# A change to a kernel

A Trainium2 kernel in Tile for eight cores. Each change is traced through the code before it is run; then its result is given, and at the end why.

## The inputs

From the reference program:

~~~python
kernel_name = 'mk_decoder_preln_d1_seqx_r4_003765'
~~~

The reference program's inputs, by name, type and shape, before any split over the cores:

~~~text
x: bfloat16 [4, 1024, 256]
ctx_2048: bfloat16 [4, 64, 512]
L0_attn_w_qkva: bfloat16 [256, 768]
L0_attn_gamma: bfloat16 [256]
L0_xattn_Wq: bfloat16 [256, 1024]
L0_xattn_Wkv: bfloat16 [512, 2048]
L0_xattn_null_kv: bfloat16 [2, 64]
L0_xattn_Wout: bfloat16 [1024, 256]
L0_xattn_ln_scale: bfloat16 [256]
L0_xattn_ln_bias: bfloat16 [256]
L0_ffn_w_gate: bfloat16 [1024, 256]
L0_ffn_w_up: bfloat16 [1024, 256]
L0_ffn_w_down: bfloat16 [256, 1024]
~~~

## The kernel

This version passes the check below. Parts that the changes do not touch are left out, as marked.

~~~python
import concourse.bass as bass
import concourse.tile as tile
from concourse import mybir
from concourse.libnrt import PhysicalAddress, get_dma_mask_from_physical, logical_to_physical_core_id
ALU = mybir.AluOpType
ACTF = mybir.ActivationFunctionType
AX = mybir.AxisListType
ET = mybir.EngineType
BF = mybir.dt.bfloat16
F32 = mybir.dt.float32
F16 = mybir.dt.float16
ALL = ("core_a", "core_b", "hbm")
MAGIC = 12582912.0
def input_shard_spec():
    return {
        "x": (("core_a", "core_b"), None, None),
        "L0_xattn_Wq": (None, ALL),
        "L0_xattn_Wout": (ALL, None),
        "L0_ffn_w_gate": (ALL, None),
        "L0_ffn_w_up": (ALL, None),
        "L0_ffn_w_down": (None, ALL),
    }
def _peers(arm):
    base = arm.logical - arm.logical % 8
    def to(rank):
        ph = logical_to_physical_core_id(base + rank, arm.pa.node_id)
        pa = PhysicalAddress.from_phys(ph, node_id=arm.pa.node_id)
        mask = get_dma_mask_from_physical(arm.pa.phys, ph)
        return dict(pid=pa.pnc, routing_id=pa.rid, dma_engine_mask=mask)
    def frm(rank):
        ph = logical_to_physical_core_id(base + rank, arm.pa.node_id)
        return bin(get_dma_mask_from_physical(ph, arm.pa.phys)).count("1")
    return arm.logical % 8, to, frm
SIM_SAFE = 75.0
Q4_FLOOR = 1e-5 * (1e-5 ** 0.5)
def kernel(tc, ins, outs):
    nc = tc.nc
    V, S, G, T = nc.vector, nc.scalar, nc.gpsimd, nc.tensor
    x = ins["x"]
    def AP(k):
        t = ins[k]
        return t[tuple(slice(None) for _ in t.shape)]
    out = outs[0]
    GROUP = [list(range(8))]
# ... lines 45 to 48 left out
    ):
        def big(name, dt=F32, shape=None):
            return pp.tile(shape or [128, 1024], dt, name=name, tag="big", bufs=2)
        def sm(name, dt=F32, shape=None):
            return pp.tile(shape or [128, 512], dt, name=name, tag="sm", bufs=4)
        def ct(name, shape, dt):
            return cp.tile(shape, dt, name=name)
        xt = ct("xt", [128, 8, 256], BF)
        xsrc = x[0].rearrange("(t p) d -> p t d", p=128)
        nc.sync.dma_start(out=xt[:, 0:4], in_=xsrc[:, 0:4])
        S.dma_start(out=xt[:, 4:8], in_=xsrc[:, 4:8])
        ctx = ct("ctx", [128, 2, 512], BF)
        nc.sync.dma_start(out=ctx[:], in_=AP("ctx_2048").rearrange("(b2 b) k c -> (b k) b2 c", b=2))
        wq = ct("wq", [128, 2, 128], BF)
        nc.sync.dma_start(out=wq[:], in_=AP("L0_xattn_Wq").rearrange("(c p) n -> p c n", p=128))
        pid = nc.sync.partition_id()
        half = pid % 2
        wqkva = ct("wqkva", [128, 2, 3, 128], BF)
        wsrc = AP("L0_attn_w_qkva").rearrange("(c p) (g n) -> p c g n", p=128, g=3)
        for c in range(2):
            nc.sync.dma_start(out=wqkva[:, c], in_=wsrc[:, c, :, bass.ds(half * 128, 128)])
        wkv = ct("wkv", [128, 4, 2, 128], BF)
        kvsrc = AP("L0_xattn_Wkv").rearrange("(c p) (g n) -> p c g n", p=128, g=2)
        for g in range(2):
            nc.sync.dma_start(out=wkv[:, :, g, :], in_=kvsrc[:, :, g, bass.ds(pid * 128, 128)])
        gam = ct("gam", [128, 2], BF)
        nc.sync.dma_start(out=gam[:], in_=AP("L0_attn_gamma").rearrange("(c p) -> p c", p=128))
        wo = ct("wo", [128, 256], BF)
        nc.sync.dma_start(out=wo[:], in_=AP("L0_xattn_Wout"))
        nkv = ct("nkv", [128, 2], BF)
        nsrc = AP("L0_xattn_null_kv").rearrange("g d -> d g")
        for h2 in range(2):
            nc.sync.dma_start(out=nkv[h2 * 64:h2 * 64 + 64], in_=nsrc)
# ... lines 82 to 97 left out
        onesb = ct("onesb", [128, 128], BF)
        V.memset(onesb[:], 1.0)
        ident = ct("ident", [128, 128], BF)
        G.affine_select(out=ident[:], in_=onesb[:], pattern=[[-1, 128]], compare_op=ALU.is_equal, fill=0.0, base=0, channel_multiplier=1)
# ... lines 102 to 105 left out
        wst = ct("wst", [128, 4], F32)
        m1536 = ct("m1536", [128, 1], F32)
# ... lines 108 to 114 left out
        nkb = ct("nkb", [128, 2, 2], BF)
# ... lines 116 to 118 left out
        idenh = ct("idenh", [128, 128], F16)
# ... lines 120 to 122 left out
        for R in range(8):
            G.memset(hsel[0:64, R, 2 * R:2 * R + 1], 1.0)
            G.memset(hsel[64:128, R, 2 * R + 1:2 * R + 2], 1.0)
        esel = ct("esel", [16, 8, 128], BF)
        def warm(n):
            pwm = big("pwm", F32, [128, 512])
            for _ in range(n):
                T.matmul(pwm[:], lhsT=wrm[:, 0:128], rhs=wrm[:], start=True, stop=True)
        yT = ct("yT", [128, 2, 512], BF)
        av = ct("av", [128, 8, 520], BF)
        wsg = ct("wsg", [128, 8, 4], F32)
        fw = ct("fw", [128, 8, 768], BF)
        fin = ct("fin", [128, 4, 8, 256], BF)
        with tc.collective(
            replica_groups=GROUP,
            shared_outs=[yT[:], av[:], wsg[:], fw[:], fin[:]],
            sems=8,
        ) as cc:
            s_y, s_av, s_ws, s_fw, *s_fin = cc.sems
            mv1 = ct("mv1", [128, 8, 2], F32)
            r1 = ct("r1", [128, 8], F32)
            xnT = ct("xnT", [128, 2, 2, 512], BF)
            a_s = ct("a_sig", [128, 2, 512], F32)
            sc = ct("scan", [128, 2, 512], F32)
# ... lines 147 to 150 left out
            wom = ct("wom", [128, 1], F32)
            woc = ct("woc", [128, 256], BF)
            wqT = ct("wqT", [128, 2, 128], BF)
            snd = ct("snd", [128, 4, 2, 520], BF)
            tv = ct("tv", [128, 8], F32)
            def stat1(t):
                st = wp.tile([128, 6], F32, name="st1", bufs=4)
                V.bn_stats(st[:], xt[:, t])
                V.bn_aggr(mv1[:, t], st[:])
            def tvar(hf):
                h_ = slice(4 * hf, 4 * hf + 4)
                V.tensor_scalar(tv[:, h_], mv1[:, h_, 1], 1e-5, 1e-24 / 256.0, ALU.add, ALU.mult)
                V.tensor_tensor(tv[:, h_], tv[:, h_], mv1[:, h_, 1], ALU.max)
            def norm1(hf):
                px = sm("px", BF, [128, 2, 512])
                for t in range(4):
                    xn = wp.tile([128, 256], BF, name="xn", bufs=8)
                    tt = hf * 4 + t
                    V.tensor_scalar(xn[:], xt[:, tt], mv1[:, tt, 0:1], r1[:, tt:tt + 1], ALU.subtract, ALU.mult)
                    for c in range(2):
                        T.transpose(px[:, c, t * 128:(t + 1) * 128], xn[:, c * 128:(c + 1) * 128], ident[:])
                return px
            def evac1(hf, px):
                V.tensor_scalar(xnT[:, hf, 0], px[:, 0], gamf[:, 0:1], None, ALU.mult)
                S.mul(xnT[:, hf, 1], px[:, 1], gamf[:, 1:2])
            def proj(hf, g):
                d = sm("pqkv%d" % g)
                for c in range(2):
                    T.matmul(d[:], lhsT=wqkva[:, c, g], rhs=xnT[:, hf, c], start=(c == 0), stop=(c == 1))
                return d
            ALLE = {ET.PE, ET.Activation, ET.DVE, ET.Pool}
            with tc.manual_schedule(engines=ALLE):
                warm(10)
                sts = [wp.tile([128, 6], F32, name="st1", bufs=6) for _ in range(6)]
                for t in range(4):
                    V.bn_stats(sts[t][:], xt[:, t])
                for t in range(4):
                    V.bn_aggr(mv1[:, t], sts[t][:])
                s67 = ct("s67", [128, 2], F32)
                q67 = ct("q67", [128, 2], F32)
                n67 = ct("n67", [128, 2], F32)
                jx = ct("jx", [128, 256], BF)
                for i in range(2):
                    S.activation(jx[:], xt[:, 6 + i], ACTF.Identity, accum_out=s67[:, i:i + 1])
                S.mul(n67[:], s67[:], -1.0 / 256.0)
                S.mul(mv1[:, 6:8, 0], s67[:], 1.0 / 256.0)
                for i in range(2):
                    S.activation(jx[:], xt[:, 6 + i], ACTF.Square, bias=n67[:, i:i + 1], accum_out=q67[:, i:i + 1])
                S.mul(mv1[:, 6:8, 1], q67[:], 1.0 / 256.0)
                for t in (4, 5):
                    V.bn_stats(sts[t][:], xt[:, t])
                for t in (4, 5):
                    V.bn_aggr(mv1[:, t], sts[t][:])
                V.tensor_scalar(tv[:], mv1[:, :, 1], 1e-5, 1e-24 / 256.0, ALU.add, ALU.mult)
                V.tensor_tensor(tv[:], tv[:], mv1[:, :, 1], ALU.max)
                lv = ct("lv1", [128, 8], F32)
                S.activation(lv[:], tv[:], ACTF.Ln)
# ... lines 208 to 212 left out
                for c in range(4):
                    for b2 in range(2):
                        T.transpose(pc[:, c, b2 * 128:(b2 + 1) * 128], ctx[:, b2, c * 128:(c + 1) * 128], ident[:])
                S.copy(wqT[:], pw[:])
                S.activation(jx[:], wo[:], ACTF.Copy, accum_out=wos[:])
                S.preload_act_table_set("sigmoid_and_others")
                V.tensor_copy(ctxT[:], pc[:])
                G.tensor_scalar(wom[:], wos[:], -1.0 / 256.0, None, ALU.mult)
                G.tensor_scalar(woc[:], wo[:], wom[:], None, ALU.add)
                for h2 in range(2):
                    ps_ = slice(h2 * 64, h2 * 64 + 64)
                    G.tensor_scalar(nkb[ps_, 0, h2:h2 + 1], nkv[ps_, 0:1], 0.125, None, ALU.mult)
                    G.tensor_copy(nkb[ps_, 1, h2:h2 + 1], nkv[ps_, 1:2])
                warm(2)
                pk = big("pk", F32, [128, 2, 256])
                def kvmm(g):
                    for c in range(4):
                        T.matmul(pk[:, g], lhsT=wkv[:, c, g], rhs=ctxT[:, c], start=(c == 0), stop=(c == 3))
                def kvev(g, dst, scl):
                    for h2 in range(2):
                        ps_ = slice(h2 * 64, h2 * 64 + 64)
                        S.activation(dst[ps_, :, h2, :], pk[ps_, g].rearrange("p (b k) -> p b k", b=4), ACTF.Copy, scale=scl)
                pxs = [sm("px", BF, [128, 2, 512]) for _ in range(2)]
                def xn1(tt):
                    hf, t = tt // 4, tt % 4
                    xn = wp.tile([128, 256], BF, name="xn", bufs=8)
                    V.tensor_scalar(xn[:], xt[:, tt], mv1[:, tt, 0:1], r1[:, tt:tt + 1], ALU.subtract, ALU.mult)
                    for c in range(2):
                        T.transpose(pxs[hf][:, c, t * 128:(t + 1) * 128], xn[:, c * 128:(c + 1) * 128], ident[:])
                kvmm(0)
                for tt in range(4):
                    xn1(tt)
                kvmm(1)
                xn1(4)
                V.tensor_tensor(xnT[:, 0], pxs[0][:], gam[:].unsqueeze(2).to_broadcast([128, 2, 512]), ALU.mult)
                kvev(0, kb, 0.125)
                a0 = proj(0, 2)
                S.activation(a_s[:, 0], a0[:], ACTF.Sigmoid)
                kv0 = proj(0, 1)
                for tt in range(5, 8):
                    xn1(tt)
                V.tensor_tensor(xnT[:, 1], pxs[1][:], gam[:].unsqueeze(2).to_broadcast([128, 2, 512]), ALU.mult)
                V.tensor_tensor_scan(sc[:, 0], a_s[:, 0], kv0[:], 0.0, ALU.mult, ALU.add)
                a1 = proj(1, 2)
                S.activation(a_s[:, 1], a1[:], ACTF.Sigmoid)
                kvev(1, vb, 1.0)
                q0 = proj(0, 0)
# ... lines 260 to 291 left out
                for g in range(2):
                    for i in range(4):
                        T.transpose(pes[g][:, i], hsel[:, g * 4 + i], ident[:])
                    V.tensor_copy(esel[:, g * 4:g * 4 + 4], pes[g][:])
                cc.wait_inc(s_y, n_y.pop(), acquire=[yT[:]])
                warm(2)
                wfj = ct("wfj", [128, 256], BF)
                for m in range(3):
                    S.activation(wfj[:], wf[:, m], ACTF.Abs, accum_out=wsum[:, m:m + 1])
                sqA = ct("sqA", [128, 2, 4, 128], BF)
                S.activation(sqA[:], snd[:, :, 0, 0:256].rearrange("p b (c j) -> p c b j", c=2), ACTF.Square)
                sqN = ct("sqN", [128, 2, 2], BF)
                S.activation(sqN[:].rearrange("p c h -> p (c h)"), snd[:, 0, 0, 512:516], ACTF.Square)
                S.preload_act_table_set("natural_log_exp_and_others")
                x2 = ct("x2", [128, 4, 256], F32)
                x2b = ct("x2b", [128, 4, 256], F32)
                mv2 = ct("mv2", [128, 4, 2], F32)
                r2 = ct("r2", [128, 4], F32)
                x2T = ct("x2T", [128, 2, 512], BF)
                def norm2(u):
                    px2 = sm("px2", BF, [128, 2, 256])
                    for i in range(2):
                        t = 2 * u + i
                        x2n = wp.tile([128, 256], BF, name="x2n")
                        V.tensor_scalar(x2n[:], x2[:, t], mv2[:, t, 0:1], r2[:, t:t + 1], ALU.subtract, ALU.mult)
                        for c in range(2):
                            T.transpose(px2[:, c, i * 128:(i + 1) * 128], x2n[:, c * 128:(c + 1) * 128], ident[:])
                    S.copy(x2T[:, :, u * 256:(u + 1) * 256], px2[:])
                def sums():
                    wsp = sm("wsp", F32, [128, 4])
                    T.matmul(wsp[:], lhsT=ones[:], rhs=wsum[:], start=True, stop=True)
                    pnrm = big("pnrm", F32, [128, 1024])
                    for c in range(2):
                        T.matmul(pnrm[:, 0:512], lhsT=onesb[:], rhs=sqA[:, c].rearrange("p b j -> p (b j)"), start=(c == 0), stop=(c == 1))
                    for c in range(2):
                        T.matmul(pnrm[:, 512:514], lhsT=onesb[:], rhs=sqN[:, c], start=(c == 0), stop=(c == 1))
                    V.tensor_copy(wst[:, 0:3], wsp[:, 0:3])
                    V.tensor_reduce(wst[:, 3:4], pnrm[:, 0:514], axis=AX.X, op=ALU.max)
                    return cc.remote_dma_broadcast_einops(wsg[:], wst[:], remote_sem=s_ws, repeat="R p f -> S p R f")
                pys = []
                for u in range(2):
                    py = sm("py", BF, [128, 2, 256])
                    pys.append(py)
                    for i in range(2):
# ... lines 336 to 339 left out
                lvs = [wp.tile([128, 2], F32, name="lv2") for _ in range(2)]
                def stats2(u):
                    s2s = [wp.tile([128, 6], F32, name="st2") for _ in range(2)]
                    for i in range(2):
                        V.bn_stats(s2s[i][:], x2[:, 2 * u + i])
                    for i in range(2):
                        V.bn_aggr(mv2[:, 2 * u + i], s2s[i][:])
                    us = slice(2 * u, 2 * u + 2)
                    S.activation(lvs[u][:], mv2[:, us, 1], ACTF.Ln, bias=eps5[:])
                    S.activation(r2[:, us], lvs[u][:], ACTF.Exp, scale=-0.5)
                V.tensor_tensor(x2[:, 0:2], pys[0][:], xo[:, 0:2], ALU.add)
                stats2(0)
                V.tensor_tensor(x2[:, 2:4], pys[1][:], xo[:, 2:4], ALU.add)
                norm2(0)
                stats2(1)
                n_ws = sums()
                norm2(1)
                for t in range(4):
                    G.tensor_tensor(x2b[:, t], x2[:, t], lnbb[:], ALU.add)
                cc.wait_inc(s_av, n_av, acquire=[av[:]])
                cc.wait_inc(s_ws, n_ws, acquire=[wsg[:]])
                anul = ct("anul", [128, 2, 16], BF)
                for c in range(2):
                    V.tensor_copy(anul[:, c].rearrange("p (r n) -> p r n", r=8), av[:, :, 512 + 2 * c:514 + 2 * c])
                nsel = ct("nsel", [128, 2, 16], BF)
                for o in range(2):
                    V.tensor_copy(nsel[:, o].rearrange("p (r n) -> p r n", r=8), av[:, :, 516 + 2 * o:518 + 2 * o])
                nbad = ct("nbad", [128, 1], F32)
                V.tensor_reduce(nbad[:], wsg[:, :, 3:4].rearrange("p r f -> p f r"), axis=AX.X, op=ALU.max)
                wmean = ct("wmean", [128, 3], F32)
                V.tensor_reduce(wmean[:], wsg[:, :, 0:3].rearrange("p r f -> p f r"), axis=AX.X, op=ALU.add)
                bad = ct("bad", [128, 1], mybir.dt.int32)
                V.tensor_scalar(bad[:], nbad[:], (SIM_SAFE / 16.0) ** 2, None, ALU.is_gt)
                V.tensor_scalar(wmean[:], wmean[:], 1.0 / 262144.0, 1e-5, ALU.mult, ALU.max)
                wsc = ct("wsc", [128, 3], F32)
# ... lines 375 to 377 left out
                for m in range(3):
                    V.tensor_scalar(th[:, m], wf[:, m], wsc[:, m:m + 1], 1536.0, ALU.mult, ALU.add)
                V.tensor_scalar(th[:], th[:], -1536.0, 1.0, ALU.add, ALU.min)
                V.tensor_scalar(tb[:], th[:], -1.0, None, ALU.max)
                P = ct("P", [128, 8, 512], BF)
                Pn = ct("Pn", [16, 512], BF)
                vwn = ct("vwn", [16, 256], BF)
                H = [slice(0, 256), slice(256, 512)]
                for u in range(2):
                    for R4 in range(2):
                        pst = big("pst", F32, [128, 4, 256])
                        for i in range(4):
                            R = R4 * 4 + i
                            for c in range(2):
                                T.matmul(pst[:, i], lhsT=av[:, R, c * 128:(c + 1) * 128], rhs=x2T[:, c, H[u]], start=(c == 0), stop=(c == 1))
                        S.activation(P[:, R4 * 4:R4 * 4 + 4, H[u]], pst[:], ACTF.Exp)
                    pnt = sm("pnt", F32, [16, 256])
                    for c in range(2):
                        T.matmul(pnt[:], lhsT=anul[:, c], rhs=x2T[:, c, H[u]], start=(c == 0), stop=(c == 1))
                    S.activation(Pn[:, H[u]], pnt[:], ACTF.Exp)
                pvn = sm("pvn", BF, [16, 256])
                for o in range(2):
                    T.transpose(pvn[:, o * 128:(o + 1) * 128], nsel[:, o], ident[:])
                V.tensor_copy(vwn[:], pvn[:])
                with tc.If(nc.values_load(bad[0:1, 0:1], engines=[ET.PE, ET.DVE, ET.Activation], min_val=0, max_val=1) != 0, preferred_fallthrough_block=False):
                    mT = ct("mT", [16, 512], BF)
                    pmT = sm("pmT", BF, [16, 512])
                    for t in range(4):
# ... lines 406 to 412 left out
                        nmx = wp.tile([128, 16], F32, name="nmx")
                        V.tensor_reduce(nmx[:], ps[:].rearrange("p (h k) -> p h k", h=16), axis=AX.X, op=ALU.max, negate=True)
                        nmb = wp.tile([128, 16], BF, name="nmb")
# ... lines 416 to 418 left out
                    for u in range(2):
# ... lines 420 to 425 left out
                        for R4 in range(2):
                            pst = big("pst2", F32, [128, 4, 256])
                            for i in range(4):
                                R = R4 * 4 + i
# ... lines 430 to 434 left out
                def denom(u):
                    pz = sm("pz", F32, [16, 256])
                    for R in range(8):
                        T.matmul(pz[:], lhsT=hsel[:, R], rhs=P[:, R, H[u]], start=(R == 0), stop=False)
                    T.matmul(pz[:], lhsT=ident[0:16, 0:16], rhs=Pn[:, H[u]], start=False, stop=True)
                    lz = wp.tile([16, 256], F32, name="lz")
                    S.activation(lz[:], pz[:], ACTF.Ln)
                    S.activation(rT[:, H[u]], lz[:], ACTF.Exp, scale=-1.0)
                def bcast(u, R4):
                    pb = big("pb", F32, [128, 4, 256])
                    for i in range(4):
                        T.matmul(pb[:, i], lhsT=esel[:, R4 * 4 + i], rhs=rT[:, H[u]], start=True, stop=True)
                    V.tensor_tensor(P[:, R4 * 4:R4 * 4 + 4, H[u]], P[:, R4 * 4:R4 * 4 + 4, H[u]], pb[:], ALU.mult)
                denom(0)
                fsnd = ct("fsnd", [128, 768], BF)
                pt = sm("pt", BF, [128, 768])
                for m in range(3):
                    for c in range(2):
                        T.transpose(pt[:, (m * 2 + c) * 128:(m * 2 + c + 1) * 128], tb[:, m, c * 128:(c + 1) * 128], ident[:])
                V.tensor_copy(fsnd[:], pt[:])
                n_fw = cc.remote_dma_broadcast_einops(fw[:], fsnd[:], remote_sem=s_fw, repeat="R p f -> S p R f")
                cc.wait_inc(s_fw, n_fw, acquire=[fw[:]])
                denom(1)
                S.preload_act_table_set("silu_and_others")
                V.tensor_tensor(Pn[:, H[0]], Pn[:, H[0]], rT[:, H[0]], ALU.mult)
                bcast(0, 0)
                bcast(0, 1)
                bcast(1, 0)
                x3 = ct("x3", [128, 4, 256], F32)
                res = ct("res", [128, 4, 256], BF)
                gu = ct("gu", [128, 4, 2], F32)
                gd = ct("gd", [128, 4, 1], F32)
                fl = ct("fl", [128, 4, 1], F32)
# ... lines 468 to 477 left out
                pos = {}
                def oproj(u):
                    po = sm("po", F32, [128, 2, 256])
                    pos[u] = po
                    for i in range(2):
                        t = 2 * u + i
                        tsl = slice(t * 128, (t + 1) * 128)
                        for R in range(8):
                            T.matmul(po[:, i], lhsT=P[:, R, tsl], rhs=av[:, R, 256:512], start=(R == 0), stop=False)
                        T.matmul(po[:, i], lhsT=Pn[:, tsl], rhs=vwn[:], start=False, stop=True)
                def ln3(u):
                    us = slice(2 * u, 2 * u + 2)
                    for i in range(2):
                        jk = wp.tile([128, 256], BF, name="jk")
                        S.activation(jk[:], pos[u][:, i], ACTF.Square, accum_out=ssq[:, 2 * u + i:2 * u + i + 1])
                    G.tensor_scalar(ssq[:, us], ssq[:, us], 1.0 / 256.0, 1e-6, ALU.mult, ALU.add)
                    G.tensor_tensor(r3[:, us], ssq[:, us], nh[:].to_broadcast([128, 2]), ALU.pow)
                    t1s = [wp.tile([128, 256], F32, name="t1") for _ in range(2)]
                    for i in range(2):
                        t = 2 * u + i
                        V.scalar_tensor_tensor(t1s[i][:], pos[u][:, i], r3[:, t:t + 1], lnsb[:], ALU.mult, ALU.mult)
                    for i in range(2):
                        t = 2 * u + i
                        V.tensor_tensor_reduce(x3[:, t], t1s[i][:], x2b[:, t], 1.0, 0.0, ALU.add, ALU.add, sx[:, t:t + 1])
                    V.tensor_scalar(nm[:, us], sx[:, us], -1.0 / 256.0, None, ALU.mult)
                xcs = {}
                def centre(u):
                    xc = wp.tile([128, 2, 256], F32, name="xc")
                    xcs[u] = xc
                    for i in range(2):
                        S.activation(xc[:, i], x3[:, 2 * u + i], ACTF.Identity, bias=nm[:, 2 * u + i:2 * u + i + 1])
                def sqx(u):
                    us = slice(2 * u, 2 * u + 2)
                    for i in range(2):
                        t = 2 * u + i
                        jk = wp.tile([128, 256], BF, name="jk")
                        S.activation(jk[:], xcs[u][:, i], ACTF.Square, accum_out=vs[:, t:t + 1])
                    G.tensor_scalar(vs[:, us], vs[:, us], 1.0 / 256.0, 1e-5, ALU.mult, ALU.add)
                    G.tensor_tensor(r4[:, us], vs[:, us], nh[:].to_broadcast([128, 2]), ALU.pow)
                    G.tensor_tensor(am[:, us], mx[:, us], r4[:, us], ALU.mult)
                xis = {}
                def quant(u):
                    us = slice(2 * u, 2 * u + 2)
                    V.tensor_reduce(mx[:, us], xcs[u][:], axis=AX.X, op=ALU.max, apply_absolute_value=True)
                    V.tensor_scalar(s1[:, us], mx[:, us], 1.0 / 127.0, Q4_FLOOR / 127.0, ALU.mult, ALU.max)
                    V.reciprocal(s1[:, us], s1[:, us])
                    for i in range(2):
                        xi = wp.tile([128, 256], F16, name="xi", bufs=4)
                        V.tensor_scalar(xi[:], xcs[u][:, i], s1[:, 2 * u + i:2 * u + i + 1], 1536.0, ALU.mult, ALU.add)
                        xis[2 * u + i] = xi
                def scales(u):
                    us = slice(2 * u, 2 * u + 2)
                    V.tensor_scalar(am[:, us], am[:, us], 1e-5, 1.0 / 127.0, ALU.max, ALU.mult)
                    for i in range(2):
                        t = 2 * u + i
                        V.tensor_scalar(gu[:, t], wmean[:, 0:2], am[:, t:t + 1], None, ALU.mult)
                    V.reciprocal(fl[:, us], gu[:, us, 1:2])
                    V.tensor_scalar(fl[:, us], fl[:, us], 1e-5 / 127.0, None, ALU.mult)
                    V.tensor_scalar(gd[:, us], gu[:, us, 1:2], wmean[:, 2:3], None, ALU.mult)
                def xit(u):
                    pxi = sm("pxi", F16, [128, 2, 256])
                    for i in range(2):
                        for c in range(2):
                            T.transpose(pxi[:, c, i * 128:(i + 1) * 128], xis[2 * u + i][:, c * 128:(c + 1) * 128], idenh[:])
                    S.activation(xiT[:, :, H[u]], pxi[:], ACTF.Identity, bias=m1536[:])
                hs, ss, his, hiTs = {}, {}, {}, {}
                def gate_up(t):
                    pg, pu = big("pg"), big("pu")
                    for m, dst in ((0, pg), (1, pu)):
                        for q in range(2):
                            for c in range(2):
                                o0 = m * 256 + c * 128
                                T.matmul(dst[:, q * 512:(q + 1) * 512], lhsT=xiT[:, c, t * 128:(t + 1) * 128], rhs=fw[:, q * 4:q * 4 + 4, o0:o0 + 128], start=(c == 0), stop=(c == 1))
                    sg = wp.tile([128, 1024], F32, name="sg")
                    S.activation(sg[:], pg[:], ACTF.Silu, scale=gu[:, t, 0:1])
                    h = wp.tile([128, 1024], F32, name="h")
                    hs[t] = h
                    V.tensor_tensor(h[:], sg[:], pu[:], ALU.mult)
                    hm = wp.tile([128, 1], F32, name="hm")
                    V.tensor_reduce(hm[:], h[:], axis=AX.X, op=ALU.max, apply_absolute_value=True)
                    si = wp.tile([128, 1], F32, name="si", bufs=4)
                    V.tensor_scalar(si[:], hm[:], 1.0 / 127.0, fl[:, t], ALU.mult, ALU.max)
                    s2 = wp.tile([128, 1], F32, name="s2", bufs=4)
                    V.reciprocal(s2[:], si[:])
                    dq = wp.tile([128, 1], F32, name="dq", bufs=4)
                    V.tensor_scalar(dq[:], si[:], gd[:, t], None, ALU.mult)
                    ss[t] = (s2, dq)
                def quant_h(t):
                    hi = wp.tile([128, 1024], F16, name="hi")
                    his[t] = hi
                    S.activation(hi[:], hs[t][:], ACTF.Copy, scale=ss[t][0][:], bias=1536.0)
                def trans_h(t):
                    ph = sm("ph", F16, [128, 8, 128])
                    hiT = wp.tile([128, 8, 128], BF, name="hiT")
                    hiTs[t] = hiT
                    for R in range(8):
                        T.transpose(ph[:, R], his[t][:, R * 128:(R + 1) * 128], idenh[:])
                    S.activation(hiT[:], ph[:], ACTF.Identity, bias=m1536[:])
                def down(t):
                    pd = sm("pd", F32, [128, 256])
                    for R in range(8):
                        T.matmul(pd[:], lhsT=hiTs[t][:, R], rhs=fw[:, R, 512:768], start=(R == 0), stop=(R == 7))
                    V.scalar_tensor_tensor(res[:, t], pd[:], ss[t][1][:], x3[:, t], ALU.mult, ALU.add)
                oproj(0)
                bcast(1, 1)
                V.tensor_tensor(Pn[:, H[1]], Pn[:, H[1]], rT[:, H[1]], ALU.mult)
                ln3(0)
                oproj(1)
                centre(0)
                quant(0)
                sqx(0)
                xit(0)
                ln3(1)
                scales(0)
                centre(1)
                quant(1)
                gate_up(0)
                sqx(1)
                xit(1)
                scales(1)
                quant_h(0)
                gate_up(1)
                trans_h(0)
                down(0)
                quant_h(1)
                gate_up(2)
                trans_h(1)
                down(1)
                quant_h(2)
                gate_up(3)
                trans_h(2)
                down(2)
                quant_h(3)
                trans_h(3)
                down(3)
            ov = out.rearrange("b (h t p) d -> p t (b h) d", p=128, h=2)
            for arm in tc.SwitchCoreId([ET.Pool, ET.SP], n=128):
                rank, to, frm = _peers(arm)
                if rank != 0:
                    for t in range(4):
                        cc.remote_dma(fin[:, t, rank], res[:, t], remote_sem=s_fin[t], **to(0))
                else:
                    cc.wait_entry_barrier(synchronizes=[])
                    for t in range(4):
                        nc.sync.dma_start(out=ov[:, t, 0], in_=res[:, t])
                        cc.wait_inc(s_fin[t], sum(frm(r) for r in range(1, 8)), acquire=[fin[:, t]])
                        nc.sync.dma_start(out=ov[:, t, 1:8], in_=fin[:, t, 1:8])
~~~

## The check

Each version is built for the chip and then run in the instruction-level simulator with its race detector on. The run must end, and the outputs must be finite and agree with the reference within bounds. A version can fail by a data race, a semaphore race, a deadlock, NaN or inf, wrong values, a read of memory that it has not written, or a refusal by the build. The simulator fills memory that was never written with NaN and refuses most reads of bytes that still belong to an earlier tile. Tile gives a tile its slot at its first write; tiles of one tag take their slots in the order in which the code first writes them, while other ready work may be reordered; a deadlock over slots is found when the kernel is built.

## Change 1, to the kernel above

~~~diff
--- before.py
+++ after.py
@@ -61,6 +61,8 @@
         nc.sync.dma_start(out=ctx[:], in_=AP("ctx_2048").rearrange("(b2 b) k c -> (b k) b2 c", b=2))
         wq = ct("wq", [128, 2, 128], BF)
         nc.sync.dma_start(out=wq[:], in_=AP("L0_xattn_Wq").rearrange("(c p) n -> p c n", p=128))
+        gam = ct("gam", [128, 2], BF)
+        nc.sync.dma_start(out=gam[:], in_=AP("L0_attn_gamma").rearrange("(c p) -> p c", p=128))
         pid = nc.sync.partition_id()
         half = pid % 2
         wqkva = ct("wqkva", [128, 2, 3, 128], BF)
@@ -71,8 +73,6 @@
         kvsrc = AP("L0_xattn_Wkv").rearrange("(c p) (g n) -> p c g n", p=128, g=2)
         for g in range(2):
             nc.sync.dma_start(out=wkv[:, :, g, :], in_=kvsrc[:, :, g, bass.ds(pid * 128, 128)])
-        gam = ct("gam", [128, 2], BF)
-        nc.sync.dma_start(out=gam[:], in_=AP("L0_attn_gamma").rearrange("(c p) -> p c", p=128))
         wo = ct("wo", [128, 256], BF)
         nc.sync.dma_start(out=wo[:], in_=AP("L0_xattn_Wout"))
         nkv = ct("nkv", [128, 2], BF)
@@ -124,21 +124,23 @@
             G.memset(hsel[0:64, R, 2 * R:2 * R + 1], 1.0)
             G.memset(hsel[64:128, R, 2 * R + 1:2 * R + 2], 1.0)
         esel = ct("esel", [16, 8, 128], BF)
-        def warm(n):
-            pwm = big("pwm", F32, [128, 512])
+        def warm(n, where=None):
+            pwm = (where or big)("pwm", F32, [128, 512])
             for _ in range(n):
                 T.matmul(pwm[:], lhsT=wrm[:, 0:128], rhs=wrm[:], start=True, stop=True)
         yT = ct("yT", [128, 2, 512], BF)
         av = ct("av", [128, 8, 520], BF)
         wsg = ct("wsg", [128, 8, 4], F32)
+        nbg = ct("nbg", [128, 8, 1], F32)
+        nst = ct("nst", [128, 1], F32)
         fw = ct("fw", [128, 8, 768], BF)
         fin = ct("fin", [128, 4, 8, 256], BF)
         with tc.collective(
             replica_groups=GROUP,
-            shared_outs=[yT[:], av[:], wsg[:], fw[:], fin[:]],
-            sems=8,
+            shared_outs=[yT[:], av[:], wsg[:], nbg[:], fw[:], fin[:]],
+            sems=9,
         ) as cc:
-            s_y, s_av, s_ws, s_fw, *s_fin = cc.sems
+            s_y, s_av, s_ws, s_nb, s_fw, *s_fin = cc.sems
             mv1 = ct("mv1", [128, 8, 2], F32)
             r1 = ct("r1", [128, 8], F32)
             xnT = ct("xnT", [128, 2, 2, 512], BF)
@@ -153,53 +155,32 @@
             wqT = ct("wqT", [128, 2, 128], BF)
             snd = ct("snd", [128, 4, 2, 520], BF)
             tv = ct("tv", [128, 8], F32)
-            def stat1(t):
-                st = wp.tile([128, 6], F32, name="st1", bufs=4)
-                V.bn_stats(st[:], xt[:, t])
-                V.bn_aggr(mv1[:, t], st[:])
-            def tvar(hf):
-                h_ = slice(4 * hf, 4 * hf + 4)
-                V.tensor_scalar(tv[:, h_], mv1[:, h_, 1], 1e-5, 1e-24 / 256.0, ALU.add, ALU.mult)
-                V.tensor_tensor(tv[:, h_], tv[:, h_], mv1[:, h_, 1], ALU.max)
-            def norm1(hf):
-                px = sm("px", BF, [128, 2, 512])
-                for t in range(4):
-                    xn = wp.tile([128, 256], BF, name="xn", bufs=8)
-                    tt = hf * 4 + t
-                    V.tensor_scalar(xn[:], xt[:, tt], mv1[:, tt, 0:1], r1[:, tt:tt + 1], ALU.subtract, ALU.mult)
-                    for c in range(2):
-                        T.transpose(px[:, c, t * 128:(t + 1) * 128], xn[:, c * 128:(c + 1) * 128], ident[:])
-                return px
-            def evac1(hf, px):
-                V.tensor_scalar(xnT[:, hf, 0], px[:, 0], gamf[:, 0:1], None, ALU.mult)
-                S.mul(xnT[:, hf, 1], px[:, 1], gamf[:, 1:2])
             def proj(hf, g):
                 d = sm("pqkv%d" % g)
                 for c in range(2):
-                    T.matmul(d[:], lhsT=wqkva[:, c, g], rhs=xnT[:, hf, c], start=(c == 0), stop=(c == 1))
+                    T.matmul(d[:], lhsT=wg[:, c, g], rhs=xnT[:, hf, c], start=(c == 0), stop=(c == 1))
                 return d
             ALLE = {ET.PE, ET.Activation, ET.DVE, ET.Pool}
             with tc.manual_schedule(engines=ALLE):
                 warm(10)
-                sts = [wp.tile([128, 6], F32, name="st1", bufs=6) for _ in range(6)]
-                for t in range(4):
-                    V.bn_stats(sts[t][:], xt[:, t])
-                for t in range(4):
-                    V.bn_aggr(mv1[:, t], sts[t][:])
+                G.tensor_copy(gamf[:], gam[:])
+                wg = ct("wg", [128, 2, 3, 128], BF)
+                for c in range(2):
+                    G.tensor_scalar(wg[:, c], wqkva[:, c], gamf[:, c:c + 1], None, ALU.mult)
+                sts = {t: wp.tile([128, 6], F32, name="st1", bufs=6) for t in (0, 1, 2, 4, 5, 6)}
                 s67 = ct("s67", [128, 2], F32)
                 q67 = ct("q67", [128, 2], F32)
                 n67 = ct("n67", [128, 2], F32)
                 jx = ct("jx", [128, 256], BF)
-                for i in range(2):
-                    S.activation(jx[:], xt[:, 6 + i], ACTF.Identity, accum_out=s67[:, i:i + 1])
-                S.mul(n67[:], s67[:], -1.0 / 256.0)
-                S.mul(mv1[:, 6:8, 0], s67[:], 1.0 / 256.0)
-                for i in range(2):
-                    S.activation(jx[:], xt[:, 6 + i], ACTF.Square, bias=n67[:, i:i + 1], accum_out=q67[:, i:i + 1])
-                S.mul(mv1[:, 6:8, 1], q67[:], 1.0 / 256.0)
-                for t in (4, 5):
+                for i, t in enumerate((3, 7)):
+                    S.activation(jx[:], xt[:, t], ACTF.Identity, accum_out=s67[:, i:i + 1])
+                    S.mul(n67[:, i:i + 1], s67[:, i:i + 1], -1.0 / 256.0)
+                    S.mul(mv1[:, t, 0:1], s67[:, i:i + 1], 1.0 / 256.0)
+                    S.activation(jx[:], xt[:, t], ACTF.Square, bias=n67[:, i:i + 1], accum_out=q67[:, i:i + 1])
+                    S.mul(mv1[:, t, 1:2], q67[:, i:i + 1], 1.0 / 256.0)
+                for t in sts:
                     V.bn_stats(sts[t][:], xt[:, t])
-                for t in (4, 5):
+                for t in sts:
                     V.bn_aggr(mv1[:, t], sts[t][:])
                 V.tensor_scalar(tv[:], mv1[:, :, 1], 1e-5, 1e-24 / 256.0, ALU.add, ALU.mult)
                 V.tensor_tensor(tv[:], tv[:], mv1[:, :, 1], ALU.max)
@@ -214,15 +195,8 @@
                     for b2 in range(2):
                         T.transpose(pc[:, c, b2 * 128:(b2 + 1) * 128], ctx[:, b2, c * 128:(c + 1) * 128], ident[:])
                 S.copy(wqT[:], pw[:])
-                S.activation(jx[:], wo[:], ACTF.Copy, accum_out=wos[:])
                 S.preload_act_table_set("sigmoid_and_others")
                 V.tensor_copy(ctxT[:], pc[:])
-                G.tensor_scalar(wom[:], wos[:], -1.0 / 256.0, None, ALU.mult)
-                G.tensor_scalar(woc[:], wo[:], wom[:], None, ALU.add)
-                for h2 in range(2):
-                    ps_ = slice(h2 * 64, h2 * 64 + 64)
-                    G.tensor_scalar(nkb[ps_, 0, h2:h2 + 1], nkv[ps_, 0:1], 0.125, None, ALU.mult)
-                    G.tensor_copy(nkb[ps_, 1, h2:h2 + 1], nkv[ps_, 1:2])
                 warm(2)
                 pk = big("pk", F32, [128, 2, 256])
                 def kvmm(g):
@@ -244,14 +218,21 @@
                     xn1(tt)
                 kvmm(1)
                 xn1(4)
-                V.tensor_tensor(xnT[:, 0], pxs[0][:], gam[:].unsqueeze(2).to_broadcast([128, 2, 512]), ALU.mult)
+                V.tensor_copy(xnT[:, 0], pxs[0][:])
                 kvev(0, kb, 0.125)
+                S.activation(jx[:], wo[:], ACTF.Copy, accum_out=wos[:])
+                G.tensor_scalar(wom[:], wos[:], -1.0 / 256.0, None, ALU.mult)
+                G.tensor_scalar(woc[:], wo[:], wom[:], None, ALU.add)
+                for h2 in range(2):
+                    ps_ = slice(h2 * 64, h2 * 64 + 64)
+                    G.tensor_scalar(nkb[ps_, 0, h2:h2 + 1], nkv[ps_, 0:1], 0.125, None, ALU.mult)
+                    G.tensor_copy(nkb[ps_, 1, h2:h2 + 1], nkv[ps_, 1:2])
                 a0 = proj(0, 2)
                 S.activation(a_s[:, 0], a0[:], ACTF.Sigmoid)
                 kv0 = proj(0, 1)
                 for tt in range(5, 8):
                     xn1(tt)
-                V.tensor_tensor(xnT[:, 1], pxs[1][:], gam[:].unsqueeze(2).to_broadcast([128, 2, 512]), ALU.mult)
+                V.tensor_copy(xnT[:, 1], pxs[1][:])
                 V.tensor_tensor_scan(sc[:, 0], a_s[:, 0], kv0[:], 0.0, ALU.mult, ALU.add)
                 a1 = proj(1, 2)
                 S.activation(a_s[:, 1], a1[:], ACTF.Sigmoid)
@@ -295,14 +276,12 @@
                     V.tensor_copy(esel[:, g * 4:g * 4 + 4], pes[g][:])
                 cc.wait_inc(s_y, n_y.pop(), acquire=[yT[:]])
                 warm(2)
+                S.preload_act_table_set("natural_log_exp_and_others")
                 wfj = ct("wfj", [128, 256], BF)
                 for m in range(3):
                     S.activation(wfj[:], wf[:, m], ACTF.Abs, accum_out=wsum[:, m:m + 1])
                 sqA = ct("sqA", [128, 2, 4, 128], BF)
-                S.activation(sqA[:], snd[:, :, 0, 0:256].rearrange("p b (c j) -> p c b j", c=2), ACTF.Square)
                 sqN = ct("sqN", [128, 2, 2], BF)
-                S.activation(sqN[:].rearrange("p c h -> p (c h)"), snd[:, 0, 0, 512:516], ACTF.Square)
-                S.preload_act_table_set("natural_log_exp_and_others")
                 x2 = ct("x2", [128, 4, 256], F32)
                 x2b = ct("x2b", [128, 4, 256], F32)
                 mv2 = ct("mv2", [128, 4, 2], F32)
@@ -320,14 +299,23 @@
                 def sums():
                     wsp = sm("wsp", F32, [128, 4])
                     T.matmul(wsp[:], lhsT=ones[:], rhs=wsum[:], start=True, stop=True)
-                    pnrm = big("pnrm", F32, [128, 1024])
+                    V.tensor_copy(wst[:], wsp[:])
+                    return cc.remote_dma_broadcast_einops(wsg[:], wst[:], remote_sem=s_ws, repeat="R p f -> S p R f")
+                def bound():
+                    S.activation(sqA[:], snd[:, :, 0, 0:256].rearrange("p b (c j) -> p c b j", c=2), ACTF.Square)
+                    S.activation(sqN[:].rearrange("p c h -> p (c h)"), snd[:, 0, 0, 512:516], ACTF.Square)
+                def bound2():
+                    pnrm = sm("pnrm", F32, [128, 512])
                     for c in range(2):
-                        T.matmul(pnrm[:, 0:512], lhsT=onesb[:], rhs=sqA[:, c].rearrange("p b j -> p (b j)"), start=(c == 0), stop=(c == 1))
+                        T.matmul(pnrm[:], lhsT=onesb[:], rhs=sqA[:, c].rearrange("p b j -> p (b j)"), start=(c == 0), stop=(c == 1))
+                    pnr2 = sm("pnr2", F32, [128, 2])
                     for c in range(2):
-                        T.matmul(pnrm[:, 512:514], lhsT=onesb[:], rhs=sqN[:, c], start=(c == 0), stop=(c == 1))
-                    V.tensor_copy(wst[:, 0:3], wsp[:, 0:3])
-                    V.tensor_reduce(wst[:, 3:4], pnrm[:, 0:514], axis=AX.X, op=ALU.max)
-                    return cc.remote_dma_broadcast_einops(wsg[:], wst[:], remote_sem=s_ws, repeat="R p f -> S p R f")
+                        T.matmul(pnr2[:], lhsT=onesb[:], rhs=sqN[:, c], start=(c == 0), stop=(c == 1))
+                    n3 = ct("n3", [128, 3], F32)
+                    V.tensor_copy(n3[:, 1:3], pnr2[:])
+                    V.tensor_reduce(n3[:, 0:1], pnrm[:], axis=AX.X, op=ALU.max)
+                    V.tensor_reduce(nst[:], n3[:], axis=AX.X, op=ALU.max)
+                    return cc.remote_dma_broadcast_einops(nbg[:], nst[:], remote_sem=s_nb, repeat="R p f -> S p R f")
                 pys = []
                 for u in range(2):
                     py = sm("py", BF, [128, 2, 256])
@@ -348,16 +336,30 @@
                     S.activation(lvs[u][:], mv2[:, us, 1], ACTF.Ln, bias=eps5[:])
                     S.activation(r2[:, us], lvs[u][:], ACTF.Exp, scale=-0.5)
                 V.tensor_tensor(x2[:, 0:2], pys[0][:], xo[:, 0:2], ALU.add)
+                n_ws = sums()
                 stats2(0)
+                bound()
                 V.tensor_tensor(x2[:, 2:4], pys[1][:], xo[:, 2:4], ALU.add)
                 norm2(0)
+                cc.wait_inc(s_av, n_av, acquire=[av[:]])
+                P = ct("P", [128, 8, 512], BF)
+                H = [slice(0, 256), slice(256, 512)]
+                def sims(u, R4):
+                    pst = big("pst", F32, [128, 4, 256])
+                    for i in range(4):
+                        R = R4 * 4 + i
+                        for c in range(2):
+                            T.matmul(pst[:, i], lhsT=av[:, R, c * 128:(c + 1) * 128], rhs=x2T[:, c, H[u]], start=(c == 0), stop=(c == 1))
+                    S.activation(P[:, R4 * 4:R4 * 4 + 4, H[u]], pst[:], ACTF.Exp)
                 stats2(1)
-                n_ws = sums()
+                sims(0, 0)
                 norm2(1)
+                n_nb = bound2()
+                sims(0, 1)
                 for t in range(4):
                     G.tensor_tensor(x2b[:, t], x2[:, t], lnbb[:], ALU.add)
-                cc.wait_inc(s_av, n_av, acquire=[av[:]])
                 cc.wait_inc(s_ws, n_ws, acquire=[wsg[:]])
+                cc.wait_inc(s_nb, n_nb, acquire=[nbg[:]])
                 anul = ct("anul", [128, 2, 16], BF)
                 for c in range(2):
                     V.tensor_copy(anul[:, c].rearrange("p (r n) -> p r n", r=8), av[:, :, 512 + 2 * c:514 + 2 * c])
@@ -365,7 +367,7 @@
                 for o in range(2):
                     V.tensor_copy(nsel[:, o].rearrange("p (r n) -> p r n", r=8), av[:, :, 516 + 2 * o:518 + 2 * o])
                 nbad = ct("nbad", [128, 1], F32)
-                V.tensor_reduce(nbad[:], wsg[:, :, 3:4].rearrange("p r f -> p f r"), axis=AX.X, op=ALU.max)
+                V.tensor_reduce(nbad[:], nbg[:].rearrange("p r f -> p f r"), axis=AX.X, op=ALU.max)
                 wmean = ct("wmean", [128, 3], F32)
                 V.tensor_reduce(wmean[:], wsg[:, :, 0:3].rearrange("p r f -> p f r"), axis=AX.X, op=ALU.add)
                 bad = ct("bad", [128, 1], mybir.dt.int32)
@@ -379,18 +381,11 @@
                     V.tensor_scalar(th[:, m], wf[:, m], wsc[:, m:m + 1], 1536.0, ALU.mult, ALU.add)
                 V.tensor_scalar(th[:], th[:], -1536.0, 1.0, ALU.add, ALU.min)
                 V.tensor_scalar(tb[:], th[:], -1.0, None, ALU.max)
-                P = ct("P", [128, 8, 512], BF)
                 Pn = ct("Pn", [16, 512], BF)
                 vwn = ct("vwn", [16, 256], BF)
-                H = [slice(0, 256), slice(256, 512)]
+                sims(1, 0)
+                sims(1, 1)
                 for u in range(2):
-                    for R4 in range(2):
-                        pst = big("pst", F32, [128, 4, 256])
-                        for i in range(4):
-                            R = R4 * 4 + i
-                            for c in range(2):
-                                T.matmul(pst[:, i], lhsT=av[:, R, c * 128:(c + 1) * 128], rhs=x2T[:, c, H[u]], start=(c == 0), stop=(c == 1))
-                        S.activation(P[:, R4 * 4:R4 * 4 + 4, H[u]], pst[:], ACTF.Exp)
                     pnt = sm("pnt", F32, [16, 256])
                     for c in range(2):
                         T.matmul(pnt[:], lhsT=anul[:, c], rhs=x2T[:, c, H[u]], start=(c == 0), stop=(c == 1))
@@ -446,6 +441,8 @@
                         T.matmul(pb[:, i], lhsT=esel[:, R4 * 4 + i], rhs=rT[:, H[u]], start=True, stop=True)
                     V.tensor_tensor(P[:, R4 * 4:R4 * 4 + 4, H[u]], P[:, R4 * 4:R4 * 4 + 4, H[u]], pb[:], ALU.mult)
                 denom(0)
+                denom(1)
+                S.preload_act_table_set("silu_and_others")
                 fsnd = ct("fsnd", [128, 768], BF)
                 pt = sm("pt", BF, [128, 768])
                 for m in range(3):
@@ -454,12 +451,11 @@
                 V.tensor_copy(fsnd[:], pt[:])
                 n_fw = cc.remote_dma_broadcast_einops(fw[:], fsnd[:], remote_sem=s_fw, repeat="R p f -> S p R f")
                 cc.wait_inc(s_fw, n_fw, acquire=[fw[:]])
-                denom(1)
-                S.preload_act_table_set("silu_and_others")
                 V.tensor_tensor(Pn[:, H[0]], Pn[:, H[0]], rT[:, H[0]], ALU.mult)
                 bcast(0, 0)
                 bcast(0, 1)
                 bcast(1, 0)
+                warm(2, sm)
                 x3 = ct("x3", [128, 4, 256], F32)
                 res = ct("res", [128, 4, 256], BF)
                 gu = ct("gu", [128, 4, 2], F32)
@@ -540,19 +536,22 @@
                         for c in range(2):
                             T.transpose(pxi[:, c, i * 128:(i + 1) * 128], xis[2 * u + i][:, c * 128:(c + 1) * 128], idenh[:])
                     S.activation(xiT[:, :, H[u]], pxi[:], ACTF.Identity, bias=m1536[:])
-                hs, ss, his, hiTs = {}, {}, {}, {}
-                def gate_up(t):
-                    pg, pu = big("pg"), big("pu")
-                    for m, dst in ((0, pg), (1, pu)):
-                        for q in range(2):
-                            for c in range(2):
-                                o0 = m * 256 + c * 128
-                                T.matmul(dst[:, q * 512:(q + 1) * 512], lhsT=xiT[:, c, t * 128:(t + 1) * 128], rhs=fw[:, q * 4:q * 4 + 4, o0:o0 + 128], start=(c == 0), stop=(c == 1))
+                hs, ss, his, hiTs, pgs, pus, sgs = {}, {}, {}, {}, {}, {}, {}
+                def proj_mm(t, m):
+                    dst = big("pgu")
+                    (pgs, pus)[m][t] = dst
+                    for q in range(2):
+                        for c in range(2):
+                            o0 = m * 256 + c * 128
+                            T.matmul(dst[:, q * 512:(q + 1) * 512], lhsT=xiT[:, c, t * 128:(t + 1) * 128], rhs=fw[:, q * 4:q * 4 + 4, o0:o0 + 128], start=(c == 0), stop=(c == 1))
+                def silu(t):
                     sg = wp.tile([128, 1024], F32, name="sg")
-                    S.activation(sg[:], pg[:], ACTF.Silu, scale=gu[:, t, 0:1])
-                    h = wp.tile([128, 1024], F32, name="h")
+                    sgs[t] = sg
+                    S.activation(sg[:], pgs[t][:], ACTF.Silu, scale=gu[:, t, 0:1])
+                def hmul(t):
+                    h = wp.tile([128, 1024], F32, name="h", bufs=3)
                     hs[t] = h
-                    V.tensor_tensor(h[:], sg[:], pu[:], ALU.mult)
+                    V.tensor_tensor(h[:], sgs[t][:], pus[t][:], ALU.mult)
                     hm = wp.tile([128, 1], F32, name="hm")
                     V.tensor_reduce(hm[:], h[:], axis=AX.X, op=ALU.max, apply_absolute_value=True)
                     si = wp.tile([128, 1], F32, name="si", bufs=4)
@@ -566,50 +565,76 @@
                     hi = wp.tile([128, 1024], F16, name="hi")
                     his[t] = hi
                     S.activation(hi[:], hs[t][:], ACTF.Copy, scale=ss[t][0][:], bias=1536.0)
+                phs = {}
                 def trans_h(t):
                     ph = sm("ph", F16, [128, 8, 128])
+                    phs[t] = ph
+                    for R in range(8):
+                        T.transpose(ph[:, R], his[t][:, R * 128:(R + 1) * 128], idenh[:])
+                def evac_h(t):
                     hiT = wp.tile([128, 8, 128], BF, name="hiT")
                     hiTs[t] = hiT
-                    for R in range(8):
-                        T.transpose(ph[:, R], his[t][:, R * 128:(R + 1) * 128], idenh[:])
-                    S.activation(hiT[:], ph[:], ACTF.Identity, bias=m1536[:])
+                    S.activation(hiT[:], phs[t][:], ACTF.Identity, bias=m1536[:])
                 def down(t):
                     pd = sm("pd", F32, [128, 256])
                     for R in range(8):
                         T.matmul(pd[:], lhsT=hiTs[t][:, R], rhs=fw[:, R, 512:768], start=(R == 0), stop=(R == 7))
-                    V.scalar_tensor_tensor(res[:, t], pd[:], ss[t][1][:], x3[:, t], ALU.mult, ALU.add)
+                    pds[t] = pd
+                def resid(t):
+                    V.scalar_tensor_tensor(res[:, t], pds[t][:], ss[t][1][:], x3[:, t], ALU.mult, ALU.add)
+                pds = {}
                 oproj(0)
                 bcast(1, 1)
                 V.tensor_tensor(Pn[:, H[1]], Pn[:, H[1]], rT[:, H[1]], ALU.mult)
+                oproj(1)
                 ln3(0)
-                oproj(1)
                 centre(0)
                 quant(0)
                 sqx(0)
                 xit(0)
                 ln3(1)
                 scales(0)
+                proj_mm(0, 0)
+                proj_mm(0, 1)
                 centre(1)
+                silu(0)
                 quant(1)
-                gate_up(0)
+                xit(1)
                 sqx(1)
-                xit(1)
+                hmul(0)
                 scales(1)
+                proj_mm(1, 0)
+                silu(1)
                 quant_h(0)
-                gate_up(1)
+                proj_mm(1, 1)
+                hmul(1)
+                proj_mm(2, 0)
                 trans_h(0)
+                silu(2)
+                evac_h(0)
+                proj_mm(2, 1)
                 down(0)
                 quant_h(1)
-                gate_up(2)
+                hmul(2)
+                resid(0)
+                proj_mm(3, 0)
                 trans_h(1)
+                silu(3)
+                evac_h(1)
+                proj_mm(3, 1)
                 down(1)
                 quant_h(2)
-                gate_up(3)
+                hmul(3)
+                resid(1)
                 trans_h(2)
+                evac_h(2)
+                quant_h(3)
                 down(2)
-                quant_h(3)
                 trans_h(3)
+                evac_h(3)
+                resid(2)
                 down(3)
+                resid(3)
             ov = out.rearrange("b (h t p) d -> p t (b h) d", p=128, h=2)
             for arm in tc.SwitchCoreId([ET.Pool, ET.SP], n=128):
                 rank, to, frm = _peers(arm)
~~~

### Trace

1. The hunks in order.
 - `gam` and its DMA move ahead of `partition_id`.
 - `warm` gains `where`. New SBUF tiles are `nbg` [128,8,1] and `nst` [128,1]; `sems=9`, with `s_nb` added.
 - `stat1`, `tvar`, `norm1` and `evac1` go; `proj` reads `wg`. Pool writes `gamf` and `wg`. Statistics split into V tiles 0,1,2,4,5,6 and S tiles 3,7.
 - `wos`, `wom`, `woc`, `nkb` move after `kvev(0)`; `xnT` becomes a plain copy.
 - The ln/exp preload moves up; `sqA`, `sqN` move into `bound`; `pnrm` moves from tag big to sm, joined by `pnr2`; `wst` takes four columns; `n3` is reduced into `nst`, which is sent to `nbg`.
 - The `s_av` wait moves up; `P` and `H` are created earlier; `sims` calls are spread out; `nbad` reads `nbg`.
 - `denom(1)` and the silu preload move up; `warm(2, sm)` is added.
 - `gate_up` splits into `proj_mm`, `silu`, `hmul`; `trans_h` and `down` lose their evacuations to `evac_h` and `resid`; `h` gets bufs=3; the tail is reordered.

2. Gamma. Old: `xnT = px * gam`. New: `wg[:, c] = wqkva[:, c] * gamf[:, c:c + 1]`, and `xnT` is a copy. Partition p of chunk c is input row c*128+p in both `wqkva` ("(c p)") and `gam` ("(c p) -> p c"), so the product over d is the same, with one bf16 rounding moved from activation to weight. Who writes `gamf`? `G.tensor_copy(gamf[:], gam[:])` precedes both `wg` operations. Its allocation is not printed; only the deleted `evac1` named it. Operands are SBUF, so Pool may take them, and the scalar is [128,1] against [128,3,128]. `proj` is first called after `wg` is assigned. Any use of `xnT` outside `proj` would be in lines left out; the printed uses all go through `proj`.

3. Statistics. `sts` has keys 0,1,2,4,5,6: six tiles, bufs=6, all live, so six slots suffice. S handles i=0,t=3 and i=1,t=7: sum, `n67` = -mean, mean into `mv1[:, t, 0:1]`, squared deviations through bias, variance into `mv1[:, t, 1:2]`. The eight rows of `mv1` are therefore all written before `tv` reads `mv1[:, :, 1]`. Rewriting `jx` is ordered by Tile's dependencies. Closed.

4. Moved `wos` group. Is `woc` or `nkb` read between the old and new place? The lines between are `warm(2)`, `kvmm`, `kvev` definition, `xn1`, the `xnT` copy and `kvev(0, kb, 0.125)`: none reads them. `wom` still follows `wos` on its producer. Closed.

5. `wst`. `V.tensor_copy(wst[:], wsp[:])` now reads column 3 of `wsp`. The matmul `T.matmul(wsp[:], lhsT=ones[:], rhs=wsum[:])` writes the whole [128,4] tile, and the same read of `wsum[:]` was in the passing version, where an unwritten fourth column would have been refused. Column 3 of `wsg` is no longer read; `wmean` takes 0:3. `wsum` is filled by the three Abs activations ahead of `sums()`.

6. Bound. `pnrm` is [128,512] F32, exactly 2 KiB, one bank; `pnr2` has its own sm slot. So the two accumulation groups do not share a bank, and the bit-clearing that the Trainium skill's PSUM page describes cannot cross. `n3[:, 1:3]` and `n3[:, 0:1]` are both written before the reduce to `nst`. The maximum equals the old one over 514 columns. `snd` is only read here. Does `nbad` see the same shape? `nbg` as "p f r" is [128,1,8], reduced to [128,1]. Yes.

7. Semaphores. Nine names: `s_y, s_av, s_ws, s_nb, s_fw` take five, leaving four for `s_fin[0..3]`. `s_nb` has one broadcast per core and one wait with the returned `n_nb`, so no other increment can meet it. Could `s_av` waiting earlier form a ring across cores? `n_av` comes from unprinted lines, all of them before the new wait: the old text used it without any intervening printed assignment after the `pys` loop. The `av` send precedes the wait on each core; the `nbg` send needs the `yT` and `av` arrivals and precedes the `s_nb` wait. No cycle.

8. sm slots (4) around here: py0, py1, wsp, px2(0), px2(1), pnrm, pnr2, pnt0, pnt1, pvn. px2(1) needs py0, read by the first `x2` add; pnrm needs wsp, read by the `wst` copy; pnr2 needs py1, read by the second `x2` add; pnt0 needs px2(0), read by `S.copy`; pnt1 and pvn need two of px2(1), pnr2 and pnrm, all read earlier. Closed. big: pst four times, each `Exp` directly following its matmuls.

9. `sims(0,0)` reads `x2T[:, :, 0:256]`, written by `norm2(0)`; `sims(1,*)` follows `norm2(1)`. All four (u,R4) pairs run before the `tc.If` and `denom`. `H` and `P` exist before the first call.

10. `denom(1)` uses Ln and Exp ahead of the silu preload, and `rT[:, H[1]]` is used later. Good.

11. sm slots in the tail: pz0, pz1, pt, pwm, po0, po1, pxi0, pxi1, ph0, pd0, ph1, pd1, ph2, pd2, ph3, pd3. po0 needs pz0 (Ln done); po1 needs pz1; pxi0 needs pt (copied to `fsnd`); pxi1 needs pwm, which has no reader beyond its writes. ph0 needs po0, last read in `ln3(0)`; pd0 needs pxi0, read in `xit(0)`, earlier. ph1 needs po1, read in `ln3(1)`; pd1 needs pxi1. ph2 needs ph0: `evac_h(0)` earlier. pd2 needs pd0: `resid(0)` stands before `proj_mm(3, 0)`. ph3 needs ph1: `evac_h(1)`. pd3 needs pd1: `resid(1)` stands before `trans_h(2)`. No cycle.

12. big slots (2): pg0, pu0, pg1, pu1, pg2, pu2, pg3, pu3. pg1 needs pg0: `silu(0)` earlier. pu1 needs pu0: `hmul(0)` earlier. pg2 needs pg1: `silu(1)`. pu2 needs pu1: `hmul(1)`. pg3 needs pg2: `silu(2)`. pu3 needs pu2: `hmul(2)`, before `proj_mm(3, 0)`. Closed.

13. SBUF rotation. `wp` gives at least two slots to a tag, since two `t1` tiles are live together. sg2 needs sg0, read in `hmul(0)`; sg3 needs sg1, read in `hmul(1)`. h3 with bufs=3 needs h0, read in `quant_h(0)`. hi2 needs hi0 (`trans_h(0)`); hi3 needs hi1 (`trans_h(1)`). hiT2 needs hiT0 (`down(0)`); hiT3 needs hiT1 (`down(1)`). Growth is a few KiB.

14. Values in the tail. `silu(0)` and `silu(1)` read `gu` from `scales(0)`; `silu(2)` follows `scales(1)`. `scales(1)` needs `am` from `sqx(1)`, which needs `mx` from `quant(1)`; the calls run in that order. `proj_mm(2, 0)` follows `xit(1)`. `oproj(1)` follows `bcast(1, 1)` and the `Pn[:, H[1]]` product. `pds` is bound before `down(0)`. All four `resid` calls write `res` before the sends.

15. Weighing. No fault appears in any printed line. The riskiest new access is `proj` through `wg`, with `gamf` allocated out of sight; the bytes are written by `G.tensor_copy(gamf[:], gam[:])` ahead of use. The tightest slot dependence is pd2 on pd0, closed by `resid(0)` before `down(2)`. The forecast is that the version passes.

Verdict before the run: it passes the check (chance of passing: 86 in 100).

### Result

The version passed the check.

## Why change 1 passed

A near version read memory that it had not written, or went out of bounds:

~~~text
concourse.bass_interp.WorkerFailure: Worker process crashed during simulation: 1 (exit code 1), 2 (exit code 1), 3 (exit code 1), 4 (exit code 1), 5 (exit code 1), 6 (exit code 1), 7 (exit code 1), 8 (exit code 1)
Worker 1 raised RuntimeError: Attempt to read data for sbuf tensor wos_198 (id: 48) accessed memory that's uninitialized
(The other workers' errors are in this exception's `raised`, and on stderr.)
~~~

From that version to this one:

~~~diff
--- before.py
+++ after.py
@@ -198,10 +198,4 @@
                 S.preload_act_table_set("sigmoid_and_others")
                 V.tensor_copy(ctxT[:], pc[:])
-                G.tensor_scalar(wom[:], wos[:], -1.0 / 256.0, None, ALU.mult)
-                G.tensor_scalar(woc[:], wo[:], wom[:], None, ALU.add)
-                for h2 in range(2):
-                    ps_ = slice(h2 * 64, h2 * 64 + 64)
-                    G.tensor_scalar(nkb[ps_, 0, h2:h2 + 1], nkv[ps_, 0:1], 0.125, None, ALU.mult)
-                    G.tensor_copy(nkb[ps_, 1, h2:h2 + 1], nkv[ps_, 1:2])
                 warm(2)
                 pk = big("pk", F32, [128, 2, 256])
@@ -228,4 +222,10 @@
                 kvev(0, kb, 0.125)
                 S.activation(jx[:], wo[:], ACTF.Copy, accum_out=wos[:])
+                G.tensor_scalar(wom[:], wos[:], -1.0 / 256.0, None, ALU.mult)
+                G.tensor_scalar(woc[:], wo[:], wom[:], None, ALU.add)
+                for h2 in range(2):
+                    ps_ = slice(h2 * 64, h2 * 64 + 64)
+                    G.tensor_scalar(nkb[ps_, 0, h2:h2 + 1], nkv[ps_, 0:1], 0.125, None, ALU.mult)
+                    G.tensor_copy(nkb[ps_, 1, h2:h2 + 1], nkv[ps_, 1:2])
                 a0 = proj(0, 2)
                 S.activation(a_s[:, 0], a0[:], ACTF.Sigmoid)
~~~

The place most easily broken is the `wos` chain. `S.activation(jx[:], wo[:], ACTF.Copy, accum_out=wos[:])` moved from before the sigmoid preload to after `kvev(0, kb, 0.125)`. Its reader, `G.tensor_scalar(wom[:], wos[:], -1.0 / 256.0, None, ALU.mult)`, has to come later in the written order, since Tile draws a read-after-write edge only from a write already traced.

In this version the reader, `woc` and the `nkb` loop moved along and stand directly after the activation. The near version moved the activation alone and left the Pool lines before `warm(2)`. The read was then traced with no earlier write of `wos`, so nothing made Pool wait for the sum. Its run stopped with "Attempt to read data for sbuf tensor wos_198" and "uninitialized". The message names the buffer, and among the lines that differ only the `wom` line reads it. Before the change, the activation stood ahead of both Pool lines.

The deciding rule comes from the code's order and the message: the write must be written before the read.

The other risks close too: `gamf` is written before `wg`, `resid(0)` precedes `down(2)`, and `pnrm` and `pnr2` are separate PSUM tiles, so neither group's first matmul clears the other's written-bits.

On a chip. No chip run of this version is shown, and a pass in the simulator leaves that open.

The trace in hindsight. The forecast was right. Step 4 decided the place that broke the near version, though in passing: "`wom` still follows `wos` on its producer" holds, because the Pool lines moved with the activation.

Two remarks do not hold. Step 15 calls pd2 on pd0 the tightest slot dependence, but twelve calls stand between `resid(0)` and `down(2)`, while pg2 on pg1 has three between `silu(1)` and `proj_mm(2, 0)`. Step 5 says that the three Abs activations fill `wsum`, but they write only its columns 0 to 2, and the write of the fourth column is not printed. Neither changes the verdict.

Recounted: nine semaphores less five leaves four for `s_fin`; six `sts` tiles fit bufs=6; sixteen sm tiles in the tail and eight `pgu` tiles are as listed.

Step 2 rested on the unprinted allocation of `gamf` and on unprinted uses of `xnT`, step 5 on the unprinted contents of `wsum`, and step 7 on the unprinted assignment of `n_av`. The result settles these for the simulator. Step 15 ranked `wg` as riskiest, while the near version failed on `wos`.

To carry over. When a producer with an `accum_out` is moved later in a Tile kernel, check that every reader of that buffer, on other engines too, still stands after it in the written order.
